# A change to a kernel

A Trainium2 kernel in raw Bass. Each change is traced through the code before it is run; then its result is given, and at the end why.

## The inputs

From the reference program:

~~~python
kernel_name = 'mk_vit_tower_cls_d1_tok_img512_d41d87'
~~~

The reference program's inputs, by name, type and shape:

~~~text
x: float32 [16, 32, 32, 29]
cls_tok: float32 [1, 1, 512]
L0_tok_W: float32 [29, 512]
L0_attn_log_lambda: float32 [128]
L0_attn_B: float32 [128, 512]
L0_attn_C: float32 [512, 128]
L0_attn_log_dt: float32 []
L0_ffn_Wa: float32 [3, 160, 160]
L0_ffn_ba: float32 [3, 160]
L0_ffn_Ws: float32 [3, 160, 160]
L0_ffn_bs: float32 [3, 160]
~~~

## The kernel

This version passes the check below. Parts that the changes do not touch are left out, as marked.

~~~python
import math
from contextlib import ExitStack
import numpy as np
import concourse.bass as bass
from concourse import mybir
F32 = mybir.dt.float32
F32R = mybir.dt.float32r
ALU = mybir.AluOpType
ACT = mybir.ActivationFunctionType
AX = mybir.AxisListType
def position_table(seq_len, d_model):
    position = np.arange(seq_len, dtype=np.float32)[:, None]
    div_term = np.exp(np.arange(0, d_model, 2, dtype=np.float32) * (-math.log(10000.0) / d_model))
    pe = np.zeros((seq_len, d_model), dtype=np.float32)
    pe[:, 0::2] = np.sin(position * div_term)
    pe[:, 1::2] = np.cos(position * div_term)
    return pe
def after(eng, sem, count):
    if isinstance(count, int) and count <= 0:
        return
    eng.wait_ge(sem, count)
SU_CENTRED, SU_BW, SU_CLSVE, SU_CLSN, SU_PARTS, SU_PE, SU_VAR, SU_CLST, SU_FFN, SU_CLSU, SU_ALL = (
    6, 7, 10, 15, 19, 27, 28, 29, 30, 31, 32)
TS_W, TS_C, TS_R, TS_PE, TS_CLST, TS_FFN, TS_CLSU, TS_CLSH = 1, 2, 3, 3, 12, 13, 14, 15
SA_ROOT, SA_C, SA_EXP, SA_FFN = 3, 4, 10, 17
IDENT, CONSTS = 4, 17
def pe_copied(k):
    return SA_C + 1 + k if k < 4 else SA_EXP + 1 + k - 4
def vit_layer(nc, x, cls_tok, tok_w, log_lambda, B, C, log_dt, Wa, ba, Ws, bs, pe, out):
    P = 128
    BATCH, GRID_H, GRID_W, F = x.shape
    D = tok_w.shape[1]
    NS = B.shape[0]
    TOK = GRID_H * GRID_W
    TPG = 4
    GT = TPG * P
    TILES = TOK // P
    GROUPS = BATCH * TOK // GT
    DC = D // P
    BLK = 32
    NB = P // BLK
    RG = NS + BLK
    GE = Wa.shape[1]
    REM = GE - P
    EPS = 1e-5
    HALF = 0.5
    NIB_A, OPC_ADD, ALU_LO, OP_START = 0, 25, 16, 10
    IN_OP = OP_START + OPC_ADD
    X_OP = 80 + OPC_ADD
    FIELDS, NIB = 4, 16
    YC = X_OP + 2
    RESULT = 100
    OUT_LO, CARRY = 128, 160
    NFEAT = 9
    KF = 2 * 2 * NFEAT
    MAGIC = 1.5 * 2.0 ** 23
# ... lines 57 to 60 left out
    with ctx:
        def sb(name, shape, dt=F32):
            return ctx.enter_context(nc.sbuf_tensor(name, shape, dt))
        def sem(name):
            return ctx.enter_context(nc.semaphore(name))
# ... lines 66 to 72 left out
        inv_decay = sb("inv_decay", [P, TILES, NS])
        w_x = sb("w_x", [P, D], F32R)
        r_x = sb("r_x", [P, RG], F32R)
        CT = sb("CT", [P, D])
# ... lines 77 to 85 left out
        hot = sb("hot", [P, NIB])
# ... lines 87 to 95 left out
        BW = sb("BW", [P, DC, RG])
# ... lines 97 to 132 left out
        sd1 = sb("sd1", [P, TPG])
        rs1 = sb("rs1", [P, 4, TPG])
        state_raw = sb("state_raw", [P, TPG, NS])
        state_in = sb("state_in", [P, TPG, NS])
        carry = sb("carry", [P, 2, TPG])
        stateT = sb("stateT", [P, 2, GT])
# ... lines 139 to 146 left out
        y = sb("y", [P, TPG, YC])
        first_hit = sb("first_hit", [P, TPG, FIELDS, NIB])
        hit_max = sb("hit_max", [P, TPG, FIELDS])
        hit_pos = sb("hit_pos", [P, TPG, FIELDS])
        marks = sb("marks", [P, TPG, 3])
        both = sb("both", [P, TPG, 2])
        masks = sb("masks", [P, 2, TPG, 2])
        active = sb("active", [P, 2, TPG])
        feat = sb("feat", [P, TPG, NFEAT], F32R)
        feat_rows = sb("feat_rows", [P, TPG, P], F32R)
        featT = sb("featT", [KF, GT], F32R)
        hid1 = sb("hid1", [P, 5, GT])
        hid2 = sb("hid2", [P, 3, GT])
        y3T = sb("y3T", [3 * REM, GT])
        y3m = sb("y3m", [P, TPG, 6])
        res = sb("res", [P, TPG, 3])
        res_c = sb("res_c", [P, TPG, 2])
        res_up = sb("res_up", [P, TPG, 2])
        res_int = sb("res_int", [P, TPG, 2])
        is_hot = sb("is_hot", [P, TPG, 2, NIB])
        is_hot2 = sb("is_hot2", [P, TPG, 2, NIB])
        carry_out = sb("carry_out", [P, TPG])
        o_sb = sb("o_sb", [P, 2, TPG, D])
        bank = [ctx.enter_context(nc.psum_tensor(f"bank{n}", [P, 512], F32)) for n in range(8)]
        ps_T, ps_small, ps_state, ps_scan = bank[0], bank[1], bank[2], bank[3]
        ps_h, ps_f = bank[4:6], bank[6:8]
        u3 = ps_state[:, 0:3 * RG].rearrange("p (c k) -> p c k", c=3)
        u1 = ps_small[:, 0:RG].unsqueeze(1)
        ps_y = ps_small[:, 0:TPG * 6].rearrange("p (c k) -> p c k", c=TPG)
        ld_b, ld_w, ld_c, ld_lam, ld_cls = (sem(n) for n in ("ld_b", "ld_w", "ld_c", "ld_lam", "ld_cls"))
        ld_pe = [sem(f"ld_pe{n}") for n in range(TILES // 2)]
        ld_f1, ld_f0, ld_f3 = sem("ld_f1"), sem("ld_f0"), sem("ld_f3")
        zeroed = sem("zeroed")
        const_step = sem("const_step")
        su_v = sem("su_v")
        su_a = sem("su_a")
# ... lines 183 to 190 left out
        u_ready, var_read, state_read = sem("u_ready"), sem("var_read"), sem("state_read")
        v1 = [sem(f"v1_{n}") for n in range(8)]
        sd1_ready = sem("sd1_ready")
        state_scaled, scan_ready, carry_ready, stateT_ready = sem("state_scaled"), sem("scan_ready"), sem("carry_ready"), sem("stateT_ready")
        h_ready = [sem(f"h_ready{c}") for c in range(TPG)]
        h_added = [sem(f"h_added{c}") for c in range(TPG)]
# ... lines 197 to 205 left out
        y3_parts, y3_copied, y3_ready = sem("y3_parts"), sem("y3_copied"), sem("y3_ready")
        p3 = [sem(f"p3_{n}") for n in range(8)]
        o_scaled, o_done = sem("o_scaled"), sem("o_done")
        o_stored = [sem("o_stored0"), sem("o_stored1")]
        block = ctx.enter_context(nc.Block())
        def load_x(eng, g, row, par):
            after(eng, x_split, g - 2)
            after(eng, v1[1], g - 2)
            eng.dma_start(x_in[:, par, :, :], xf[bass.ds(row, GT), :].rearrange("(c p) f -> p c f", p=P)
                          ).then_inc(x_loaded[par], 16)
        def store(eng, g, b, half, par):
            after(eng, o_done, g + 1)
            eng.dma_start(out[b, 1 + half * GT:1 + (half + 1) * GT, :].rearrange("(c p) d -> p c d", p=P),
                          o_sb[:, par, :, :]).then_inc(o_stored[par], 16)
        @block.sync
        def _(sp):
            sp.dma_start(B_sb[:, :], B).then_inc(ld_b, 16)
            sp.wait_ge(zeroed, 1)
            for n in range(NB):
                sp.dma_start(W4[n * BLK:n * BLK + F, :], tok_w).then_inc(ld_w, 16)
            for c in range(0, TILES, 2):
                sp.dma_start(pe_sb[:, c:c + 2, :], pe[c * P:(c + 2) * P, :].rearrange("(c p) d -> p c d", p=P)
                             ).then_inc(ld_pe[c // 2], 16)
            sp.dma_start(cls_sb[:, :], cls_tok[0, :, :].to_broadcast([P, D])).then_inc(ld_cls, 16)
            load_x(sp, 1, 0, 1)
            load_x(sp, 2, GT, 0)
            sp.wait_ge(zeroed, 4)
            for m, (w, bb) in enumerate(pipes):
                sp.dma_start(top1[:, m, :], w[1, 0:P, :]).then_inc(ld_f1, 16)
                sp.dma_start(bot1[:, m, :], w[1, P:GE, :]).then_inc(ld_f1, 16)
                sp.dma_start(top0[:, m, :], w[0, 0:P, :]).then_inc(ld_f0, 16)
                sp.dma_start(bias_main[:, :, m:m + 1], bb[0:2, 0:P].rearrange("l (p o) -> p l o", o=1),
                             allow_slow_non_contiguous=True).then_inc(ld_f0, 16)
            for q in range(2):
                for m, (w, bb) in enumerate(pipes):
                    r = slice(REM * (2 * q + m), REM * (2 * q + m + 1))
                    sp.dma_start(diag1[r, r], w[1, P:GE, P:GE]).then_inc(ld_f1, 16)
                    sp.dma_start(rem0[r, :], w[0, P:GE, :]).then_inc(ld_f0, 16)
                    sp.dma_start(bias_rem[r, :].unsqueeze(2), bb[0:2, P:GE].rearrange("l (p o) -> p l o", o=1),
                                 allow_slow_non_contiguous=True).then_inc(ld_f0, 16)
            for m, (w, bb) in enumerate(pipes):
                for o, row, q in ((0, RESULT, 0), (1, RESULT, 1), (2, RESULT + 1, 1)):
                    col = 2 * o + m
                    r = slice(REM * (2 * q + m), REM * (2 * q + m + 1))
                    sp.dma_start(w3[:, q, col:col + 1], w[2, row, 0:P].unsqueeze(1),
                                 allow_slow_non_contiguous=True).then_inc(ld_f3, 16)
                    sp.dma_start(w3[r, 2, col:col + 1], w[2, row, P:GE].unsqueeze(1),
                                 allow_slow_non_contiguous=True).then_inc(ld_f3, 16)
                    sp.dma_start(b3[col:col + 1, :], bb[2, row:row + 1].unsqueeze(0)).then_inc(ld_f3, 16)
            load_x(sp, 3, 2 * GT, 1)
            load_x(sp, 4, 3 * GT, 0)
            sp.wait_ge(o_done, 1)
            sp.dma_start(out[:, 0, :], o_sb[0:BATCH, 0, 0, :]).then_inc(o_stored[0], 16)
            load_x(sp, 5, 4 * GT, 1)
            store(sp, 1, 0, 0, 1)
            load_x(sp, 6, 5 * GT, 0)
            store(sp, 2, 0, 1, 0)
            with sp.Fori(1, BATCH - 2) as b:
                for half in range(2):
                    load_x(sp, 2 * b + 5 + half, (2 * b + 4 + half) * GT, 1 - half)
                    store(sp, 2 * b + 1 + half, b, half, 1 - half)
            store(sp, GROUPS - 3, BATCH - 2, 0, 1)
            store(sp, GROUPS - 2, BATCH - 2, 1, 0)
            store(sp, GROUPS - 1, BATCH - 1, 0, 1)
            store(sp, GROUPS, BATCH - 1, 1, 0)
            sp.wait_ge(o_stored[1], 16 * BATCH)
            sp.wait_ge(o_stored[0], 16 * (BATCH + 1))
        @block.gpsimd
        def _(pool):
            g = nc.gpsimd
            g.memset(W4[:, :], 0.0).then_inc(zeroed, 1)
            g.memset(ident[:, :], 0.0).then_inc(const_step, 1)
            g.memset(tri[:, :], 1.0).then_inc(const_step, 1)
            g.memset(diag1[:, :], 0.0).then_inc(zeroed, 1)
            g.memset(w3[:, :, :], 0.0).then_inc(zeroed, 1)
            g.memset(b3[:, :], 0.0).then_inc(zeroed, 1)
            pool.wait_ge(const_step, 2)
            g.affine_select(out=ident[:, :], in_=ident[:, :], compare_op=ALU.not_equal, fill=1.0, base=0,
                            pattern=[[-1, P]], channel_multiplier=1).then_inc(const_step, 1)
            g.affine_select(out=tri[:, :], in_=tri[:, :], compare_op=ALU.is_ge, fill=0.0, base=0,
                            pattern=[[1, P]], channel_multiplier=-1).then_inc(const_step, 1)
            imp = dict(allow_small_or_imprecise_dtypes=True)
            g.iota(t_row[:, :], pattern=[[1, TOK]], base=1, channel_multiplier=0, **imp).then_inc(const_step, 1)
            g.iota(t_col[:, :], pattern=[[P, TILES]], base=1, channel_multiplier=1, **imp).then_inc(const_step, 1)
            g.iota(nib_w[:, :, :], pattern=[[0, FIELDS], [-1, NIB]], base=NIB, channel_multiplier=0, **imp).then_inc(const_step, 1)
            g.iota(hot[:, :], pattern=[[1, NIB]], base=0, channel_multiplier=0, **imp).then_inc(const_step, 1)
            g.memset(x_parts[:, :, :, :, :].bitcast(F32), 0.0).then_inc(const_step, 1)
            g.memset(zf[:, :, :, :], 0.0).then_inc(const_step, 1)
            g.memset(spread1[:, :, :], 0.0).then_inc(const_step, 1)
            g.memset(ones4[:, :], 1.0).then_inc(const_step, 1)
            g.memset(feat_rows[:, :, :].bitcast(F32), 0.0).then_inc(const_step, 1)
            g.memset(pick3[:, :], 0.0).then_inc(const_step, 1)
            for k in range(3):
                pool.wait_ge(const_step, CONSTS - 3 + k)
                g.affine_select(out=pick3[:, :], in_=pick3[:, :], compare_op=ALU.not_equal, fill=1.0, base=-REM * k,
                                pattern=[[-1, 6]], channel_multiplier=1).then_inc(const_step, 1)
            pool.wait_ge(const_step, CONSTS)
            def split_x(n, par):
                after(pool, x_loaded[par], 16 * n["load"])
                after(pool, xT_ready, n["g"] - 2)
                parts, xin = x_parts[:, par, :, :, :], x_in[:, par, :, :]
                g.tensor_tensor(parts[:, :, 0, 0:F], xin, ones4[:, :].unsqueeze(2).to_broadcast([P, TPG, F]), ALU.mult).then_inc(x_hi, 1)
                g.tensor_copy(parts[:, :, 2, 0:F], xin).then_inc(x_hi, 1)
                after(pool, x_hi, 2 * n["g"])
                g.tensor_tensor(parts[:, :, 1, 0:F], xin, parts[:, :, 0, 0:F].bitcast(F32), ALU.subtract)
                g.tensor_tensor(parts[:, :, 3, 0:F], xin, parts[:, :, 0, 0:F].bitcast(F32), ALU.subtract
                                ).then_inc(x_split, 1)
            pool.wait_ge(su_a, 2)
            g.tensor_scalar(ld_col[:, :], ll_col[:, 0:1], ll_col[:, 1:2], -1.0, ALU.mult, ALU.mult).then_inc(clip_step, 1)
            g.tensor_scalar(ld_row[:, :], ll_row[:, :], ll_col[:, 1:2], -1.0, ALU.mult, ALU.mult).then_inc(clip_step, 1)
            pool.wait_ge(clip_step, 2)
            for c in range(TILES):
                g.tensor_scalar(inv_decay[:, c, :], ld_row[:, :], t_col[:, c:c + 1], -30.0, ALU.mult, ALU.max
                                ).then_inc(clip_step, 1)
            g.tensor_scalar(decayT[:, :], t_row[:, :], ld_col[:, 0:1], -30.0, ALU.mult, ALU.max).then_inc(clip_step, 1)
            pool.wait_ge(clip_step, 3 + TILES)
            g.tensor_scalar(inv_decay[:, :, :], inv_decay[:, :, :], 0.0, None, ALU.min).then_inc(clip_step, 1)
            g.tensor_scalar(decayT[:, :], decayT[:, :], 0.0, None, ALU.min).then_inc(clip_step, 1)
            split_x(dict(g=1, load=1), 1)
            split_x(dict(g=2, load=1), 0)
            pool.wait_ge(su_a, SA_EXP)
            g.tensor_scalar(inv_decay[:, :, :], inv_decay[:, :, :], 1e6, None, ALU.min).then_inc(decay_ready, 1)
            split_x(dict(g=3, load=2), 1)
            split_x(dict(g=4, load=2), 0)
            with pool.Fori(1, BATCH - 1) as b:
                for half in range(2):
                    split_x(dict(g=2 * b + 3 + half, load=b + 2), 1 - half)
        @block.scalar
        def _(act):
            a = nc.scalar
            act.dma_start(ll_col[:, 0:1], log_lambda.unsqueeze(1)).then_inc(ld_lam, 16)
            act.dma_start(ll_row[:, :], log_lambda.unsqueeze(0).to_broadcast([P, NS])).then_inc(ld_lam, 16)
            act.dma_start(ll_col[:, 1:2], log_dt.unsqueeze(0).to_broadcast([P, 1])).then_inc(ld_lam, 16)
            act.dma_start(C_sb[:, :, :], C.rearrange("(c p) n -> p c n", p=P)).then_inc(ld_c, 16)
            act.wait_ge(ld_lam, 48)
            a.activation(ll_col[:, :], ll_col[:, :], ACT.Exp).then_inc(su_a, 1)
            a.activation(ll_row[:, :], ll_row[:, :], ACT.Exp).then_inc(su_a, 1)
            act.wait_ge(su_v, SU_CLSVE)
            a.activation(cls_sd[:, :], cls_ve[:, :], ACT.Sqrt).then_inc(su_a, 1)
            act.wait_ge(su_t, TS_C)
            a.copy(CT[:, :], bank[3][:, :]).then_inc(su_a, 1)
            for c in range(TILES):
                if c == 4:
                    act.wait_ge(clip_step, 5 + TILES)
                    a.activation(decayT[:, :], decayT[:, :], ACT.Exp).then_inc(su_a, 1)
                    a.activation(inv_decay[:, :, :], inv_decay[:, :, :], ACT.Exp, scale=-1.0).then_inc(su_a, 1)
                act.wait_ge(su_tp, c + 1)
                if c >= 2:
# ... lines 354 to 359 left out
            def copy_featT(s):
                n = P if isinstance(s, int) and s == 0 else GT
                act.wait_ge(featT_ready, s + 1)
                a.copy(featT[:, 0:n], ps_T[0:KF, 0:n]).then_inc(featT_copied, 1)
            def relu(s, k):
                n = P if isinstance(s, int) and s == 0 else GT
                act.wait_ge(f_ready[k], s + 1)
                dst = hid1[:, k, 0:n] if k < 5 else hid2[:, k - 5, 0:n]
                a.activation(dst, ps_f[k % 2][:, 0:n], ACT.Relu, bias=bias_rem[:, 1:2] if k == 7 else 0.0
                             ).then_inc(f_relu[k], 1)
            def copy_y3T(s):
                n = P if isinstance(s, int) and s == 0 else GT
                act.wait_ge(y3_parts, s + 1)
                a.activation(y3T[:, 0:n], ps_small[0:3 * REM, 0:n], ACT.Identity, bias=b3[:, 0:1]).then_inc(y3_copied, 1)
            def copy_xT(g, par):
                act.wait_ge(xT_ready, g)
                after(act, h_ready[TPG - 1], g - 2)
                a.copy(xT[:, par, :], ps_T[:, :]).then_inc(xT_copied, 1)
            def sqrt1(g):
                act.wait_ge(v1[3], g)
                a.activation(sd1[:, :], ve1[:, :], ACT.Sqrt).then_inc(sd1_ready, 1)
            def sqrt2(g, nt):
                act.wait_ge(ve2_ready, g + 1)
                a.activation(sd2[:, 0:nt], ve2[:, 0:nt], ACT.Sqrt).then_inc(sd2_ready, 1)
            def scale_out(s, par, tiles, nstore, last):
                act.wait_ge(scale_ready, s + 1)
                after(act, o_stored[par], 16 * nstore)
                for c in tiles:
                    ins = a.activation(o_sb[:, par, c, :], h1[:, par, c, :], ACT.Identity,
                                       bias=out_bias[:, par, c:c + 1], scale=out_scale[:, par, c:c + 1])
                if last:
                    ins.then_inc(o_scaled, 1)
            def step(s, par, nstore, x_part=True, early=True, mid=True):
                cls = isinstance(s, int) and s == 0
                relu(s, 0)
                relu(s, 1)
                relu(s, 2)
                relu(s, 3)
                if early:
                    sqrt1(s + 2)
                relu(s, 4)
                scale_out(s, par, range(1 if cls else 2), nstore, cls)
                if mid:
                    sqrt2(s + 1, TPG)
                relu(s, 5)
                if not cls:
                    scale_out(s, par, range(2, TPG), nstore, True)
                relu(s, 6)
                if x_part:
                    copy_xT(s + 3, 1 - par)
                relu(s, 7)
                if mid:
                    copy_featT(s + 1)
                copy_y3T(s)
# ... lines 414 to 431 left out
        def _(dve):
            v = nc.vector
            done = [0]
            def su(ins):
                done[0] += 1
                ins.then_inc(su_v, 1)
                dve.wait_ge(su_v, done[0])
# ... lines 439 to 517 left out
            assert done[0] == SU_CLSU
            def u_1(g, tile0):
                dve.wait_ge(u_ready, g)
                v.tensor_tensor(q_prod[:, 0:3, :], u3[:, :, NS:NS + F], pe_var[:, tile0:tile0 + 3, 0:F], ALU.add)
                v.tensor_tensor(q_prod[:, 3:4, :], u1[:, :, NS:NS + F], pe_var[:, tile0 + 3:tile0 + 4, 0:F], ALU.add
                                ).then_inc(var_read, 1)
            def u_2(g, par):
                dve.wait_ge(var_read, g)
                v.tensor_tensor(q_prod[:, :, :], q_prod[:, :, :], x_in[:, par, :, :], ALU.mult).then_inc(v1[1], 1)
            def u_3(g):
                dve.wait_ge(v1[1], g)
                v.reduce_sum(q_sum[:, :], q_prod[:, :, :], axis=AX.X).then_inc(v1[0], 1)
            def u_4(g, tile0):
                dve.wait_ge(v1[0], g)
                v.scalar_tensor_tensor(ve1[:, :], q_sum[:, :], 1.0 / D, var_pe[:, tile0:tile0 + TPG, 1], ALU.mult, ALU.add
                                       ).then_inc(v1[2], 1)
            def u_5(g):
                dve.wait_ge(v1[2], g)
                v.tensor_scalar(ve1[:, :], ve1[:, :], 0.0, EPS, ALU.max, ALU.add).then_inc(v1[3], 1)
            def u_state(g, tile0):
                v.tensor_tensor(state_raw[:, 3:4, :], u1[:, :, 0:NS], pe_state[:, tile0 + 3:tile0 + 4, :], ALU.add)
                v.tensor_tensor(state_raw[:, 0:3, :], u3[:, :, 0:NS], pe_state[:, tile0:tile0 + 3, :], ALU.add
                                ).then_inc(state_read, 1)
            def newton(k, sems, n, t, sd, ve, nt):
                if k:
                    dve.wait_ge(sems[k - 1], n)
                if k == 0:
                    ins = v.reciprocal(t[:, 0, 0:nt], sd)
                elif k == 1:
                    ins = v.tensor_tensor(t[:, 1, 0:nt], t[:, 0, 0:nt], t[:, 0, 0:nt], ALU.mult)
                elif k == 2:
                    ins = v.scalar_tensor_tensor(t[:, 2, 0:nt], t[:, 1, 0:nt], -0.5, ve, ALU.mult, ALU.mult)
                else:
                    ins = v.scalar_tensor_tensor(t[:, 3, 0:nt], t[:, 2, 0:nt], 1.5, t[:, 0, 0:nt], ALU.add, ALU.mult)
                ins.then_inc(sems[k], 1)
            def newton1(k, g):
                if k == 0:
                    dve.wait_ge(sd1_ready, g)
                newton(k, v1[4:8], g, rs1, sd1[:, :], ve1[:, :], TPG)
            def newton2(k, g, nt):
                if k == 0:
                    dve.wait_ge(sd2_ready, g + 1)
                newton(k, v2[0:4], g + 1, rs2, sd2[:, 0:nt], ve2[:, 0:nt], nt)
            def u_scale(g, tile0):
                dve.wait_ge(v1[7], g)
                after(dve, scan_ready, g - 1)
                for c in range(TPG):
                    ins = v.scalar_tensor_tensor(state_in[:, c, :], state_raw[:, c, :], rs1[:, 3, c:c + 1],
                                                 inv_decay[:, tile0 + c, :], ALU.mult, ALU.mult)
                ins.then_inc(state_scaled, 1)
            def early_b(g, par, tile0):
                start = carry_cls[:, 0:1] if par else carry[:, 1, TPG - 1:TPG]
                after(dve, h_ready[TPG - 1], g - 2)
                dve.wait_ge(scan_ready, g)
                v.tensor_tensor_scan(carry[:, par, :], ones4[:, :], ps_scan[:, P - 1:GT:P], start, ALU.mult, ALU.add
                                     ).then_inc(carry_ready, 1)
                for c in range(TPG):
                    if c == 1:
                        dve.wait_ge(carry_ready, g)
                    ins = v.scalar_tensor_tensor(stateT[:, par, c * P:(c + 1) * P], ps_scan[:, c * P:(c + 1) * P],
                                                 start if c == 0 else carry[:, par, c - 1:c],
                                                 decayT[:, (tile0 + c) * P:(tile0 + c + 1) * P], ALU.add, ALU.mult)
                ins.then_inc(stateT_ready, 1)
            def h_add(g, par, tile0, c):
                if c == 0:
                    after(dve, o_scaled, g - 1)
                dve.wait_ge(h_ready[c], g)
                v.tensor_tensor(h1[:, par, c, :], ps_h[c % 2][:, :], pe_sb[:, tile0 + c, :], ALU.add
                                ).then_inc(h_added[c], 1)
            def h_bn(g, par, c):
                dve.wait_ge(h_added[c], g)
                ins = v.bn_stats(st2[:, c, :], h1[:, par, c, :])
                if c == TPG - 1:
                    ins.then_inc(h_stat, 1)
            def h_aggregate(g, nt):
                v.memset(feat[:, 0:nt, NFEAT - 1:NFEAT].bitcast(F32), 1.0)
                for c in range(nt):
                    ins = v.bn_aggr(mv2[:, c, :], st2[:, c, :])
                ins.then_inc(v2[4], 1)
            def h_eps(g, nt):
                dve.wait_ge(v2[4], g + 1)
                v.tensor_scalar(ve2[:, 0:nt], mv2[:, 0:nt, 1], EPS, None, ALU.add).then_inc(ve2_ready, 1)
            def h_norm(g, par, nt):
                T = slice(0, nt)
                dve.wait_ge(v2[3], g + 1)
                v.tensor_scalar(out_scale[:, par, T], rs2[:, 3, T], 1.0, None, ALU.add)
                v.scalar_tensor_tensor(out_bias[:, par, T], mv2[:, T, 0], -1.0, rs2[:, 3, T], ALU.mult, ALU.mult
                                       ).then_inc(scale_ready, 1)
            def h_y(g, par, nt):
                for c in range(nt):
                    ins = v.tensor_scalar(y[:, c, :], h1[:, par, c, 0:YC], mv2[:, c, 0:1], rs2[:, 3, c:c + 1],
                                          ALU.subtract, ALU.mult)
                ins.then_inc(y_done, 1)
            def features(g, par, nt):
                n, T = g + 1, slice(0, nt)
                dve.wait_ge(y_done, n)
                fields = y[:, T, ALU_LO:ALU_LO + FIELDS * NIB]
                weights = nib_w[:, :, :].rearrange("p f k -> p (f k)").unsqueeze(1).to_broadcast([P, nt, FIELDS * NIB])
                v.scalar_tensor_tensor(first_hit[:, T, :, :].rearrange("p c f k -> p c (f k)"), fields, HALF, weights,
                                       ALU.is_gt, ALU.mult).then_inc(hits_done, 1)
                v.tensor_scalar(marks[:, T, :], y[:, T, 0:3], HALF, None, ALU.is_gt).then_inc(marks_done, 1)
                v.tensor_copy(feat[:, T, 4:8:2], y[:, T, X_OP:X_OP + 2]).then_inc(op_hi_done, 1)
                dve.wait_ge(hits_done, n)
                v.reduce_max(hit_max[:, T, :], first_hit[:, T, :, :], axis=AX.X).then_inc(max_done, 1)
                dve.wait_ge(marks_done, n)
                v.tensor_tensor(both[:, T, :], marks[:, T, 1:3], marks[:, T, 0:1].to_broadcast([P, nt, 2]), ALU.mult
                                ).then_inc(both_done, 1)
                dve.wait_ge(op_hi_done, n)
                v.tensor_tensor(feat[:, T, 5:8:2], y[:, T, X_OP:X_OP + 2], feat[:, T, 4:8:2].bitcast(F32), ALU.subtract)
                dve.wait_ge(max_done, n)
                v.tensor_scalar(hit_pos[:, T, :], hit_max[:, T, :], -1.0, float(NIB), ALU.mult, ALU.add
                                ).then_inc(pos_done, 1)
                dve.wait_ge(both_done, n)
                v.tensor_copy(masks[:, par, T, 0], both[:, T, 0])
                v.tensor_tensor(masks[:, par, T, 1], both[:, T, 1], both[:, T, 0], ALU.is_gt).then_inc(masks_done, 1)
                dve.wait_ge(pos_done, n)
                v.scalar_tensor_tensor(feat[:, T, 0:4], hit_max[:, T, :], 0.0, hit_pos[:, T, :], ALU.is_gt, ALU.mult
                                       ).then_inc(feat_done, 1)
                dve.wait_ge(masks_done, n)
                v.tensor_tensor(active[:, par, T], masks[:, par, T, 0], masks[:, par, T, 1], ALU.add)
                dve.wait_ge(feat_done, n)
                after(dve, featT_ready, g)
                for m in range(2):
                    ins = v.tensor_tensor(
                        feat_rows[:, T, m * KF // 2:(m + 1) * KF // 2].rearrange("p c (d f) -> p c d f", d=2),
                        feat[:, T, :].bitcast(F32).unsqueeze(2).to_broadcast([P, nt, 2, NFEAT]),
                        masks[:, par, T, m:m + 1].unsqueeze(3).to_broadcast([P, nt, 2, NFEAT]), ALU.mult)
                ins.then_inc(rows_ready, 1)
            def k_step(k, s, par, nt):
                n, T = s + 1, slice(0, nt)
                if k == 0:
                    dve.wait_ge(y3_ready, n)
                    ins = v.tensor_tensor(y3m[:, T, :].rearrange("p c (o m) -> p c o m", m=2),
                                          ps_y[:, T, :].rearrange("p c (o m) -> p c o m", m=2),
                                          masks[:, par, T, :].unsqueeze(2).to_broadcast([P, nt, 3, 2]), ALU.mult)
                    ins.then_inc(p3[0], 1)
                    return
                dve.wait_ge(p3[k - 1], n)
                if k == 1:
                    ins = v.tensor_tensor(res[:, T, :], y3m[:, T, 0:6:2], y3m[:, T, 1:6:2], ALU.add)
                elif k == 2:
                    ins = v.tensor_scalar(res_c[:, T, :], res[:, T, 0:2], 0.0, float(NIB - 1), ALU.max, ALU.min)
                elif k == 3:
                    v.tensor_scalar(carry_out[:, T], res[:, T, 2], HALF, None, ALU.is_gt)
                    ins = v.tensor_scalar(res_up[:, T, :], res_c[:, T, :], MAGIC, None, ALU.add)
                elif k == 4:
                    ins = v.tensor_scalar(res_int[:, T, :], res_up[:, T, :], -MAGIC, None, ALU.add)
                elif k == 5:
                    ins = v.tensor_tensor(is_hot[:, T, :, :],
                                          hot[:, :].unsqueeze(1).unsqueeze(1).to_broadcast([P, nt, 2, NIB]),
                                          res_int[:, T, :].unsqueeze(3).to_broadcast([P, nt, 2, NIB]), ALU.is_equal)
                elif k == 6:
                    ins = v.scalar_tensor_tensor(is_hot2[:, T, :, :].rearrange("p c o k -> p c (o k)"),
                                                 is_hot[:, T, :, :].rearrange("p c o k -> p c (o k)"), 2.0,
                                                 active[:, par, T].unsqueeze(2).to_broadcast([P, nt, 2 * NIB]),
                                                 ALU.mult, ALU.mult)
                else:
                    dve.wait_ge(o_scaled, n)
                    lo = o_sb[:, par, T, OUT_LO:CARRY]
                    v.tensor_tensor(lo, lo, is_hot2[:, T, :, :].rearrange("p c o k -> p c (o k)"), ALU.add)
                    hi = o_sb[:, par, T, CARRY]
                    v.tensor_tensor(hi, hi, carry_out[:, T], ALU.add).then_inc(o_done, 1)
                    return
                ins.then_inc(p3[k], 1)
            def step(s, par, early=True, mid=True):
                cls = isinstance(s, int) and s == 0
                nt_before = 1 if isinstance(s, int) and s == 1 else TPG
                mt, et, mp = TPG * par, TPG * (1 - par), 1 - par
                k = lambda n: None if cls else k_step(n, s - 1, 1 - par, nt_before)
                if not mid:
                    for n in range(8):
                        k(n)
                    return
                g = s + 2
                h_add(s + 1, mp, mt, 0)
                k(0)
                h_add(s + 1, mp, mt, 1)
                k(1)
                h_bn(s + 1, mp, 0)
                if early:
                    u_1(g, et)
                k(2)
                if early:
                    u_2(g, par)
                k(3)
                h_add(s + 1, mp, mt, 2)
                if early:
                    u_3(g)
                    u_state(g, et)
                    u_4(g, et)
                k(4)
                h_bn(s + 1, mp, 1)
                if early:
                    u_5(g)
                h_add(s + 1, mp, mt, 3)
                k(5)
                h_bn(s + 1, mp, 2)
                k(6)
                if early:
                    newton1(0, g)
                k(7)
                if early:
                    newton1(1, g)
                h_bn(s + 1, mp, 3)
                if early:
                    newton1(2, g)
                dve.wait_ge(h_stat, s + 1)
                h_aggregate(s + 1, TPG)
                if early:
                    newton1(3, g)
                h_eps(s + 1, TPG)
                if early:
                    u_scale(g, et)
                for n in range(4):
                    newton2(n, s + 1, TPG)
                h_norm(s + 1, mp, TPG)
                h_y(s + 1, mp, TPG)
                if early:
                    early_b(g, par, et)
                features(s + 1, mp, TPG)
            u_1(1, 0)
            u_2(1, 1)
            u_3(1)
            u_4(1, 0)
            u_5(1)
            u_state(1, 0)
            for n in range(4):
                newton1(n, 1)
            dve.wait_ge(decay_ready, 1)
            u_scale(1, 0)
            dve.wait_ge(su_t, TS_CLSH)
            su(v.tensor_tensor(h1[:, 0, 0, :], bank[4][:, :], cls_sb[:, :], ALU.add))
            assert done[0] == SU_ALL
            v.bn_stats(st2[:, 0, :], h1[:, 0, 0, :]).then_inc(h_aggr, 1)
            dve.wait_ge(h_aggr, 1)
            h_aggregate(0, 1)
            h_eps(0, 1)
            for n in range(4):
                newton2(n, 0, 1)
            h_norm(0, 0, 1)
            h_y(0, 0, 1)
            features(0, 0, 1)
            early_b(1, 1, 0)
            step(0, 0)
            step(1, 1)
            step(2, 0)
            with dve.Fori(1, BATCH - 1) as b:
                step(2 * b + 1, 1)
                step(2 * b + 2, 0)
            step(GROUPS - 1, 1, early=False)
            step(GROUPS, 0, early=False, mid=False)
            for n in range(8):
                k_step(n, GROUPS, 0, TPG)
        @block.tensor
        def _(pe_):
            t = nc.tensor
            tile = lambda c: slice(c * P, (c + 1) * P)
            count = [0]
            def su(ins):
                count[0] += 1
                ins.then_inc(su_t, 1)
            pe_.wait_ge(const_step, IDENT)
            pe_.wait_ge(su_v, SU_CENTRED)
            for c in range(DC):
                t.transpose(bank[0][:, tile(c)], B_sb[:, tile(c)], ident[:, :])
            for c in range(DC):
                ins = t.transpose(bank[1][:, tile(c)], W4c[:, tile(c)], ident[:, :])
# ... lines 785 to 836 left out
            def early_x(g, par):
                pe_.wait_ge(x_split, g)
                after(pe_, featT_copied, g - 2)
                for c in range(TPG):
                    ins = t.transpose(ps_T[:, tile(c)], x_parts[:, par, c, :, :].rearrange("p n k -> p (n k)").bitcast(F32),
                                      ident[:, :])
                ins.then_inc(xT_ready, 1)
            def early_u(g, par):
                pe_.wait_ge(xT_copied, g)
                after(pe_, state_read, g - 1)
                after(pe_, p3[0], g - 2)
                for c in range(TPG):
                    ins = t.matmul(u3[:, c, :] if c < 3 else ps_small[:, 0:RG], xT[:, par, tile(c)], r_x[:, :],
                                   start=True, stop=True)
                ins.then_inc(u_ready, 1)
            def early_s(g):
                pe_.wait_ge(state_scaled, g)
                after(pe_, stateT_ready, g - 1)
                for c in range(TPG):
                    ins = t.matmul(ps_scan[:, tile(c)], state_in[:, c, :], tri[:, :], start=True, stop=True)
                ins.then_inc(scan_ready, 1)
            def mid_h(g, par, c):
                if c == 0:
                    pe_.wait_ge(stateT_ready, g)
                if c >= 2:
                    pe_.wait_ge(h_added[c - 2], g)
                else:
                    after(pe_, h_added[c + 2], g - 1)
                t.matmul(ps_h[c % 2][:, :], xT[:, par, tile(c)], w_x[:, :], start=True, stop=False)
                t.matmul(ps_h[c % 2][:, :], stateT[:, par, tile(c)], CT[:, :], start=False, stop=True
                         ).then_inc(h_ready[c], 1)
            def back_f(s, nt):
                pe_.wait_ge(rows_ready, s + 1)
                after(pe_, xT_copied, min(s + 2, GROUPS) if isinstance(s, int) else s + 2)
                for c in range(nt):
                    ins = t.transpose(ps_T[:, tile(c)], feat_rows[:, c, :].bitcast(F32),
                                      ident[:, :])
                ins.then_inc(featT_ready, 1)
            def bank_free(s, k):
                if k >= 2:
                    pe_.wait_ge(f_relu[k - 2], s + 1)
                else:
                    after(pe_, f_relu[k + 6], s)
            def back_1(s, k, n):
                if k == 0:
                    pe_.wait_ge(featT_copied, s + 1)
                bank_free(s, k)
                t.matmul(ps_f[k % 2][:, 0:n], w_feat[:, k, :], featT[:, 0:n], start=True, stop=True).then_inc(f_ready[k], 1)
            def back_2(s, q, n):
                k = 5 + q
                bank_free(s, k)
                o = ps_f[k % 2][:, 0:n]
                t.matmul(o, w_feat[:, k, :], featT[:, 0:n], start=True, stop=False)
                for m in range(2):
                    t.matmul(o, w2_main[:, m, :], hid1[:, 2 * q + m, 0:n], start=False, stop=False)
                pe_.wait_ge(f_relu[4], s + 1)
                t.matmul(o, w2_rem_main[:, q, :], hid1[:, 4, 0:n], start=False, stop=True).then_inc(f_ready[k], 1)
            def back_2r(s, n):
                bank_free(s, 7)
                o = ps_f[1][:, 0:n]
                t.matmul(o, w2_rem[:, :], hid1[:, 4, 0:n], start=True, stop=False)
                for k in range(4):
                    ins = t.matmul(ps_f[1][REM * k:REM * (k + 1), 0:n], w2_main_rem[:, k % 2, :], hid1[:, k, 0:n],
                                   start=False, stop=True)
                ins.then_inc(f_ready[7], 1)
            def back_3(s, n, early_g):
                pe_.wait_ge(f_relu[7], s + 1)
                after(pe_, state_read, early_g)
                after(pe_, p3[0], s)
                for k in range(3):
                    ins = t.matmul(ps_small[REM * k:REM * (k + 1), 0:n], w3[:, k, :], hid2[:, k, 0:n], start=True, stop=True)
                ins.then_inc(y3_parts, 1)
            def back_4(s, nt):
                pe_.wait_ge(y3_copied, s + 1)
                for c in range(nt):
                    ins = t.matmul(ps_y[:, c, :], y3T[:, tile(c)], pick3[:, :], start=True, stop=True)
                ins.then_inc(y3_ready, 1)
            def step(s, par, x_part=True, early=True, mid=True):
                cls = isinstance(s, int) and s == 0
                n = P if cls else GT
                if mid:
                    mid_h(s + 1, 1 - par, 0)
                if not cls:
                    back_4(s - 1, 1 if isinstance(s, int) and s == 1 else TPG)
                if mid:
                    mid_h(s + 1, 1 - par, 1)
                back_1(s, 0, n)
                back_1(s, 1, n)
                if early:
                    early_u(s + 2, par)
                if mid:
                    mid_h(s + 1, 1 - par, 2)
                back_1(s, 2, n)
                back_1(s, 3, n)
                if mid:
                    mid_h(s + 1, 1 - par, 3)
                back_1(s, 4, n)
                back_2(s, 0, n)
                if early:
                    early_s(s + 2)
                back_2(s, 1, n)
                if x_part:
                    early_x(s + 3, 1 - par)
                back_2r(s, n)
                if mid:
                    back_f(s + 1, TPG)
                back_3(s, n, s + 2 if early else GROUPS)
            early_x(1, 1)
            early_u(1, 1)
            pe_.wait_ge(su_v, SU_CLSU)
            pe_.wait_ge(su_a, SA_FFN)
            su(t.matmul(bank[4][:, :], stateT_cls[:, :], CT[:, :], start=True, stop=True))
            assert count[0] == TS_CLSH
            early_s(1)
            early_x(2, 0)
            pe_.wait_ge(su_v, SU_ALL)
            pe_.wait_ge(ld_f3, 16 * 18)
            back_f(0, 1)
            step(0, 0)
            step(1, 1)
            step(2, 0)
            with pe_.Fori(1, BATCH - 2) as b:
                step(2 * b + 1, 1)
                step(2 * b + 2, 0)
            step(GROUPS - 3, 1)
            step(GROUPS - 2, 0, x_part=False)
            step(GROUPS - 1, 1, x_part=False, early=False)
            step(GROUPS, 0, x_part=False, early=False, mid=False)
            back_4(GROUPS, TPG)
_INS = ["x", "cls_tok", "L0_tok_W", "L0_attn_log_lambda", "L0_attn_B", "L0_attn_C", "L0_attn_log_dt",
        "L0_ffn_Wa", "L0_ffn_ba", "L0_ffn_Ws", "L0_ffn_bs"]
def kernel(**inputs):
    import concourse.bacc as bacc
    from concourse.bass_utils import run_bass_kernel_spmd
    nc = bacc.Bacc("TRN2", target_bir_lowering=False, num_devices=1)
    arrays, args = {}, []
    def give(name, a):
        arrays[name] = a
        args.append(nc.dram_tensor(name, a.shape, mybir.dt.from_np(a.dtype), kind="ExternalInput").ap())
    for name in _INS:
        a = np.ascontiguousarray(inputs[name])
        give(f"in_{name}", a.reshape(1) if a.ndim == 0 else a)
    batch, height, width, _ = arrays["in_x"].shape
    d_model = arrays["in_L0_tok_W"].shape[1]
    give("pe", position_table(height * width, d_model))
    out = nc.dram_tensor("out", (batch, height * width + 1, d_model), F32, kind="ExternalOutput").ap()
    vit_layer(nc, *args, out)
    r = run_bass_kernel_spmd(nc, [arrays], core_ids=[0])
    return r.results[0]["out"]
~~~

## The check

Each version is built for the chip and then run in the instruction-level simulator with its race detector on. The run must end, and the outputs must be finite and agree with the reference within bounds. A version can fail by a data race, a semaphore race, a deadlock, NaN or inf, wrong values, a read of memory that it has not written, or a refusal by the build. The simulator fills memory that was never written with NaN and refuses most reads of bytes that still belong to an earlier tile. The race detector takes semaphore waits and drains, with what follows from them, as order. Queue order serves between TensorE's matmuls and transposes, except in the row-tile case below; on another engine it does not order a compute instruction's write after an earlier compute instruction's read, whatever the distance. It also counts as data races, when nothing orders them, two engines on one PSUM bank and 32-partition quadrant, reads included; two matmuls from different row tiles of one tiling mode into one bank and quadrant; and two Pool instructions in which different Q7 cores both read or both write the same 16 partitions, the cores being counted from each operand's start partition. A wait on an engine's compute instruction covers its earlier compute instructions. Most reads of SBUF or PSUM bytes last written under another tensor's name are refused, padding included.

## Change 1, to the kernel above

~~~diff
--- before.py
+++ after.py
@@ -164,6 +164,7 @@
         res_up = sb("res_up", [P, TPG, 2])
         res_int = sb("res_int", [P, TPG, 2])
         is_hot = sb("is_hot", [P, TPG, 2, NIB])
+        active2 = sb("active2", [P, TPG])
         is_hot2 = sb("is_hot2", [P, TPG, 2, NIB])
         carry_out = sb("carry_out", [P, TPG])
         o_sb = sb("o_sb", [P, 2, TPG, D])
@@ -327,9 +328,31 @@
             g.tensor_scalar(inv_decay[:, :, :], inv_decay[:, :, :], 1e6, None, ALU.min).then_inc(decay_ready, 1)
             split_x(dict(g=3, load=2), 1)
             split_x(dict(g=4, load=2), 0)
-            with pool.Fori(1, BATCH - 1) as b:
+            def write_result(s, par, nt):
+                n, T = s + 1, slice(0, nt)
+                pool.wait_ge(p3[4], n)
+                g.tensor_tensor(is_hot[:, T, :, :], hot[:, :].unsqueeze(1).unsqueeze(1).to_broadcast([P, nt, 2, NIB]),
+                                res_int[:, T, :].unsqueeze(3).to_broadcast([P, nt, 2, NIB]), ALU.is_equal)
+                g.tensor_tensor(active2[:, T], active[:, par, T], active[:, par, T], ALU.add).then_inc(p3[5], 1)
+                pool.wait_ge(p3[5], n)
+                g.tensor_tensor(is_hot2[:, T, :, :].rearrange("p c o k -> p c (o k)"),
+                                is_hot[:, T, :, :].rearrange("p c o k -> p c (o k)"),
+                                active2[:, T].unsqueeze(2).to_broadcast([P, nt, 2 * NIB]), ALU.mult).then_inc(p3[6], 1)
+                pool.wait_ge(p3[6], n)
+                pool.wait_ge(o_scaled, n)
+                lo, hi = o_sb[:, par, T, OUT_LO:CARRY], o_sb[:, par, T, CARRY]
+                g.tensor_tensor(lo, lo, is_hot2[:, T, :, :].rearrange("p c o k -> p c (o k)"), ALU.add)
+                g.tensor_tensor(hi, hi, carry_out[:, T], ALU.add).then_inc(o_done, 1)
+            write_result(0, 0, 1)
+            split_x(dict(g=5, load=3), 1)
+            write_result(1, 1, TPG)
+            split_x(dict(g=6, load=3), 0)
+            with pool.Fori(2, BATCH - 1) as b:
                 for half in range(2):
+                    write_result(2 * b - 2 + half, half, TPG)
                     split_x(dict(g=2 * b + 3 + half, load=b + 2), 1 - half)
+            for n in range(GROUPS - 4, GROUPS + 1):
+                write_result(n, n % 2, TPG)
         @block.scalar
         def _(act):
             a = nc.scalar
@@ -558,13 +581,14 @@
                 if k == 0:
                     dve.wait_ge(sd2_ready, g + 1)
                 newton(k, v2[0:4], g + 1, rs2, sd2[:, 0:nt], ve2[:, 0:nt], nt)
-            def u_scale(g, tile0):
-                dve.wait_ge(v1[7], g)
-                after(dve, scan_ready, g - 1)
-                for c in range(TPG):
-                    ins = v.scalar_tensor_tensor(state_in[:, c, :], state_raw[:, c, :], rs1[:, 3, c:c + 1],
-                                                 inv_decay[:, tile0 + c, :], ALU.mult, ALU.mult)
-                ins.then_inc(state_scaled, 1)
+            def u_scale(g, tile0, c):
+                if c == 0:
+                    dve.wait_ge(v1[7], g)
+                    after(dve, scan_ready, g - 1)
+                ins = v.scalar_tensor_tensor(state_in[:, c, :], state_raw[:, c, :], rs1[:, 3, c:c + 1],
+                                             inv_decay[:, tile0 + c, :], ALU.mult, ALU.mult)
+                if c == TPG - 1:
+                    ins.then_inc(state_scaled, 1)
             def early_b(g, par, tile0):
                 start = carry_cls[:, 0:1] if par else carry[:, 1, TPG - 1:TPG]
                 after(dve, h_ready[TPG - 1], g - 2)
@@ -634,6 +658,7 @@
                 v.scalar_tensor_tensor(feat[:, T, 0:4], hit_max[:, T, :], 0.0, hit_pos[:, T, :], ALU.is_gt, ALU.mult
                                        ).then_inc(feat_done, 1)
                 dve.wait_ge(masks_done, n)
+                after(dve, o_done, g - 1)
                 v.tensor_tensor(active[:, par, T], masks[:, par, T, 0], masks[:, par, T, 1], ALU.add)
                 dve.wait_ge(feat_done, n)
                 after(dve, featT_ready, g)
@@ -658,26 +683,11 @@
                 elif k == 2:
                     ins = v.tensor_scalar(res_c[:, T, :], res[:, T, 0:2], 0.0, float(NIB - 1), ALU.max, ALU.min)
                 elif k == 3:
+                    after(dve, o_done, s)
                     v.tensor_scalar(carry_out[:, T], res[:, T, 2], HALF, None, ALU.is_gt)
                     ins = v.tensor_scalar(res_up[:, T, :], res_c[:, T, :], MAGIC, None, ALU.add)
-                elif k == 4:
+                else:
                     ins = v.tensor_scalar(res_int[:, T, :], res_up[:, T, :], -MAGIC, None, ALU.add)
-                elif k == 5:
-                    ins = v.tensor_tensor(is_hot[:, T, :, :],
-                                          hot[:, :].unsqueeze(1).unsqueeze(1).to_broadcast([P, nt, 2, NIB]),
-                                          res_int[:, T, :].unsqueeze(3).to_broadcast([P, nt, 2, NIB]), ALU.is_equal)
-                elif k == 6:
-                    ins = v.scalar_tensor_tensor(is_hot2[:, T, :, :].rearrange("p c o k -> p c (o k)"),
-                                                 is_hot[:, T, :, :].rearrange("p c o k -> p c (o k)"), 2.0,
-                                                 active[:, par, T].unsqueeze(2).to_broadcast([P, nt, 2 * NIB]),
-                                                 ALU.mult, ALU.mult)
-                else:
-                    dve.wait_ge(o_scaled, n)
-                    lo = o_sb[:, par, T, OUT_LO:CARRY]
-                    v.tensor_tensor(lo, lo, is_hot2[:, T, :, :].rearrange("p c o k -> p c (o k)"), ALU.add)
-                    hi = o_sb[:, par, T, CARRY]
-                    v.tensor_tensor(hi, hi, carry_out[:, T], ALU.add).then_inc(o_done, 1)
-                    return
                 ins.then_inc(p3[k], 1)
             def step(s, par, early=True, mid=True):
                 cls = isinstance(s, int) and s == 0
@@ -685,56 +695,53 @@
                 mt, et, mp = TPG * par, TPG * (1 - par), 1 - par
                 k = lambda n: None if cls else k_step(n, s - 1, 1 - par, nt_before)
                 if not mid:
-                    for n in range(8):
+                    for n in range(5):
                         k(n)
                     return
                 g = s + 2
                 h_add(s + 1, mp, mt, 0)
                 k(0)
+                h_bn(s + 1, mp, 0)
+                k(1)
                 h_add(s + 1, mp, mt, 1)
-                k(1)
-                h_bn(s + 1, mp, 0)
+                k(2)
                 if early:
                     u_1(g, et)
-                k(2)
+                k(3)
                 if early:
                     u_2(g, par)
-                k(3)
                 h_add(s + 1, mp, mt, 2)
+                k(4)
                 if early:
                     u_3(g)
                     u_state(g, et)
                     u_4(g, et)
-                k(4)
                 h_bn(s + 1, mp, 1)
                 if early:
                     u_5(g)
                 h_add(s + 1, mp, mt, 3)
-                k(5)
                 h_bn(s + 1, mp, 2)
-                k(6)
                 if early:
                     newton1(0, g)
-                k(7)
+                h_bn(s + 1, mp, 3)
                 if early:
                     newton1(1, g)
-                h_bn(s + 1, mp, 3)
-                if early:
-                    newton1(2, g)
                 dve.wait_ge(h_stat, s + 1)
                 h_aggregate(s + 1, TPG)
                 if early:
+                    newton1(2, g)
+                h_eps(s + 1, TPG)
+                if early:
                     newton1(3, g)
-                h_eps(s + 1, TPG)
-                if early:
-                    u_scale(g, et)
                 for n in range(4):
+                    if early:
+                        u_scale(g, et, n)
                     newton2(n, s + 1, TPG)
                 h_norm(s + 1, mp, TPG)
                 h_y(s + 1, mp, TPG)
+                features(s + 1, mp, TPG)
                 if early:
                     early_b(g, par, et)
-                features(s + 1, mp, TPG)
             u_1(1, 0)
             u_2(1, 1)
             u_3(1)
@@ -744,7 +751,8 @@
             for n in range(4):
                 newton1(n, 1)
             dve.wait_ge(decay_ready, 1)
-            u_scale(1, 0)
+            for c in range(TPG):
+                u_scale(1, 0, c)
             dve.wait_ge(su_t, TS_CLSH)
             su(v.tensor_tensor(h1[:, 0, 0, :], bank[4][:, :], cls_sb[:, :], ALU.add))
             assert done[0] == SU_ALL
@@ -766,7 +774,7 @@
                 step(2 * b + 2, 0)
             step(GROUPS - 1, 1, early=False)
             step(GROUPS, 0, early=False, mid=False)
-            for n in range(8):
+            for n in range(5):
                 k_step(n, GROUPS, 0, TPG)
         @block.tensor
         def _(pe_):
@@ -932,12 +940,12 @@
                     mid_h(s + 1, 1 - par, 3)
                 back_1(s, 4, n)
                 back_2(s, 0, n)
-                if early:
-                    early_s(s + 2)
                 back_2(s, 1, n)
                 if x_part:
                     early_x(s + 3, 1 - par)
                 back_2r(s, n)
+                if early:
+                    early_s(s + 2)
                 if mid:
                     back_f(s + 1, TPG)
                 back_3(s, n, s + 2 if early else GROUPS)
~~~

### Trace

1. The hunks in order.
 - `active2` [P, TPG] is added, 16 bytes per partition.
 - Pool gains `write_result`: it reads `hot`, `res_int`, `active`, `carry_out`, writes `is_hot`, `active2`, `is_hot2`, `o_sb`, and increments `p3[5]`, `p3[6]`, `o_done`. Its loop now starts at 2, with two calls peeled before and five after.
 - `u_scale` is split by c; `state_scaled` comes at c=3.
 - `features` waits on `o_done` at g-1 before writing `active`.
 - `k_step` keeps k=0..4, and k=3 waits on `o_done` at s.
 - DVE `step` is reordered: bn, h_add, newton1 and u_scale interleaved, `features` before `early_b`.
 - The prologue calls `u_scale` four times; the epilogue runs five k steps.
 - PE: `early_s` moves behind `back_2r`.

2. Pool trip counts. TILES covers two groups per image, so GROUPS = 2·BATCH. Peeled calls are s=0 (nt=1) and s=1. The loop's b=2 gives s=2,3 with splits g=7,8, load 4. The last b=BATCH-2 gives s=GROUPS-6, GROUPS-5 and splits GROUPS-1, GROUPS. The tail runs GROUPS-4..GROUPS. Every s appears once; splits 5 and 6 are peeled with load=3, matching the old b=1. Parity: s=2b-2+half uses par=half, and the tail uses n%2. `o_done` ends at GROUPS+1, which the last store needs.

3. Are operands legal on Pool? All are SBUF fp32 starting at partition 0, none in PSUM, so each Q7 core keeps to its own 16 partitions. The old `is_equal` patterns are reused unchanged. The doubling of `active` replaces the constant 2.0, and `is_hot * (2*active)` equals `(is_hot*2)*active` for these small exact values. The Trainium skill does not list which comparisons Pool's `tensor_tensor` takes; the GPSIMD page only describes it as a general elementwise operation. A small residual risk remains.

4. Pool read-after-write. `is_hot` and `active2` are followed by `p3[5]` and a wait for n, which covers the earlier instruction too. `is_hot2` is followed by `p3[6]` and its wait. The inputs `res_int`, `carry_out` and `active` were written on DVE before or at k=4, covered by `pool.wait_ge(p3[4], n)`. `hot` was Pool's, covered by the wait on CONSTS. `o_sb` comes from ACT, covered by `o_scaled` ≥ n. The `lo` columns 128..159 and `hi` column 160 are disjoint. The store waits for `o_done` on the second add, which covers the first.

5. Does Pool overwrite a buffer still being read? `is_hot2` is read by the lo add of s-1 and rewritten at s. Pool has no direct wait on that add. But DVE's k=3 of s has `after(dve, o_done, s)`, which means `write_result(s-1)` finished; k=4 follows and raises `p3[4]` to s+1, which Pool awaits. The path closes. `is_hot` and `active2` close the same way, also through `p3[6]`.

6. DVE writes against Pool reads. `carry_out` at k=3 and `res_int` at k=4 are both behind `o_done` ≥ s. `res_up` was read by k=4 of s-1; `write_result(s-1)` waited on that `p3[4]`, so it is ordered. `active[par]` at group g was last read by `write_result(g-2)`, whose increment makes `o_done` g-1, exactly the wait. For g=0 and 1 the count is not positive and nothing is read earlier in that half.

7. Deadlock through the new waits? In DVE step s, `features(s+1)` needs `write_result(s-1)`.
 - That needs k=4 of s-1 (earlier in this step), `o_scaled` ≥ s (ACT step s-1), and on the Pool queue `split_x(s+3)`.
 - The split needs `xT_ready` ≥ s+1 (PE step s-2) and load s+3.
 - The load needs `x_split` and `v1[1]` ≥ s+1 (`u_2` in DVE step s-1). On SP it stands behind `store(s-2)`, needing `write_result(s-2)`, which precedes the split on Pool.
 
 First trips: step 1 needs `write_result(0)`, behind splits 3 and 4; load 4 needs `v1[1]` ≥ 2 from step 0, present. Load 5 needs `o_done` ≥ 1, and split 5 follows `write_result(0)`. Load 6 follows store 1, needing `write_result(1)`, which precedes split 6. At the end k=3 of GROUPS needs `write_result(GROUPS-1)`, whose k=4 ran in the last step. No cycle.

8. ACT's side. `scale_out(s)` needs the store of s-2, hence k=4 in DVE step s-1 and no work of ACT step s. That store's preceding load s+2 needs only `x_split` and `v1[1]` ≥ s. The printed lines omit how `nstore` is passed; its count is not touched by this change.

9. PE with `early_s` moved. Before it stand `back_2`, `early_x` and `back_2r`, which need ACT relus; `back_2r` needs `f_relu[5]`, which stands behind `sqrt2` on ACT, hence `h_eps`. On DVE, within a step `h_eps` precedes every `u_scale` call; nothing up to `features` needs scan g. Then `early_s(s+2)` needs `state_scaled`, and its `stateT_ready` ≥ s+1 came from the previous `early_b`. `back_f(s+1)` needs `rows_ready`, from `features`, now before `early_b`. `early_b` needs `scan_ready`, issued before `back_f`. Nothing circles. `u_scale` needs only scan g-1.

10. Does moving `features` or `early_b` expose a DVE reuse? The last column of `feat` is set to 1.0 in the next step; `back_f` waits for `rows_ready`, and next `h_ready` follows it on PE, so this write is ordered. `y` is rewritten behind the same chain. The overwrite of `carry` is ordered by `scan_ready` g, which had `stateT_ready` g-1. `state_raw` and `rs1` row 3 were read by u_scale g-1, which precedes `state_scaled`, then scan g-1, already awaited by the previous `early_b`.

11. DVE reads in the new order. `u_state` precedes the `v1[2]` increment, so `v1[7]` covers it. Each newton stage waits on its predecessor whatever lies between. `h_bn(0)` overwrites `st2` after the previous `v2[4]` wait. `h_bn(3)` still raises `h_stat`, last of four. k=1 still waits `p3[0]`. `h_add(2)` needs `mid_h` 2, which needs only `h_added[0]`; `early_u` before it needs `p3[0]` from k=0, issued earlier.

12. PSUM. `early_s` still writes bank 3 after `stateT_ready` g-1, so DVE's reads are complete. Bank 1 passes between `early_u`, `back_3` and `back_4` under unchanged `state_read`, `p3[0]` and `y3_copied` waits. The h banks are handed back by `h_added`.

13. Semaphores. `p3[5]`, `p3[6]` and `o_done` are now incremented only by Pool, each once per group in order; no printed DVE increment of them remains. The 16-byte growth is negligible.

14. Weighing: no fault found. The riskiest access is Pool's rewrite of `is_hot2` against its own previous add, closed by `after(dve, o_done, s)` at k=3 followed by `pool.wait_ge(p3[4], n)`. What remains is Pool's acceptance of `is_equal` and the unprinted lines. The forecast is a pass.

Verdict before the run: it passes the check (chance of passing: 86 in 100).

### Result

The version was refused by the build.

~~~text
AssertionError: tensor_tensor on nc.gpsimd: is_equal with in0 dt.float32, in1 dt.float32 and out dt.float32 has no Pool-engine datapath: with a floating-point out the Pool engine runs only pow, or add, subtract and mult on floating-point inputs (neuron-cc: NCC_IBIR766 "the Pool engine only supports pow/add/subtract/mult for float TensorTensor", or NCC_IXCG966 / NCC_IXCG083 when in0 is a 32- or 64-bit integer); use nc.vector.tensor_tensor
  line 991, in kernel: vit_layer(nc, *args, out)
  line 274, in vit_layer: @block.gpsimd
  line 346, in _: write_result(0, 0, 1)
  line 334, in write_result: g.tensor_tensor(is_hot[:, T, :, :], hot[:, :].unsqueeze(1).unsqueeze(1).to_broadcast([P, nt, 2, NIB]),
~~~

## Trying a fix

The message refuses the first instruction of `write_result(0, 0, 1)`: with float32 inputs and output, a Pool `tensor_tensor` takes pow, add, subtract and mult, not `is_equal`. The change moved the comparison of `hot` with `res_int` from DVE's k=5 to `g.tensor_tensor`. Step 3 named this as a residual risk, but forecast acceptance. The other `tensor_tensor` calls of `write_result` use add and mult. The repair puts the comparison on an engine that takes it in this form and must still order Pool behind it. DVE ran it before, with one instruction; on Pool it would need more than one. DVE's k=5 then raises `p3[5]`, so Pool needs its own counts: `p3[6]` after `active2`, and the now unused `p3[7]` after `is_hot2`. Both runs of five k steps become six.

~~~diff
--- before.py
+++ after.py
@@ -331,13 +331,11 @@
             def write_result(s, par, nt):
                 n, T = s + 1, slice(0, nt)
-                pool.wait_ge(p3[4], n)
-                g.tensor_tensor(is_hot[:, T, :, :], hot[:, :].unsqueeze(1).unsqueeze(1).to_broadcast([P, nt, 2, NIB]),
-                                res_int[:, T, :].unsqueeze(3).to_broadcast([P, nt, 2, NIB]), ALU.is_equal)
-                g.tensor_tensor(active2[:, T], active[:, par, T], active[:, par, T], ALU.add).then_inc(p3[5], 1)
                 pool.wait_ge(p3[5], n)
+                g.tensor_tensor(active2[:, T], active[:, par, T], active[:, par, T], ALU.add).then_inc(p3[6], 1)
+                pool.wait_ge(p3[6], n)
                 g.tensor_tensor(is_hot2[:, T, :, :].rearrange("p c o k -> p c (o k)"),
                                 is_hot[:, T, :, :].rearrange("p c o k -> p c (o k)"),
-                                active2[:, T].unsqueeze(2).to_broadcast([P, nt, 2 * NIB]), ALU.mult).then_inc(p3[6], 1)
-                pool.wait_ge(p3[6], n)
+                                active2[:, T].unsqueeze(2).to_broadcast([P, nt, 2 * NIB]), ALU.mult).then_inc(p3[7], 1)
+                pool.wait_ge(p3[7], n)
                 pool.wait_ge(o_scaled, n)
                 lo, hi = o_sb[:, par, T, OUT_LO:CARRY], o_sb[:, par, T, CARRY]
@@ -687,6 +685,10 @@
                     v.tensor_scalar(carry_out[:, T], res[:, T, 2], HALF, None, ALU.is_gt)
                     ins = v.tensor_scalar(res_up[:, T, :], res_c[:, T, :], MAGIC, None, ALU.add)
+                elif k == 4:
+                    ins = v.tensor_scalar(res_int[:, T, :], res_up[:, T, :], -MAGIC, None, ALU.add)
                 else:
-                    ins = v.tensor_scalar(res_int[:, T, :], res_up[:, T, :], -MAGIC, None, ALU.add)
+                    ins = v.tensor_tensor(is_hot[:, T, :, :],
+                                          hot[:, :].unsqueeze(1).unsqueeze(1).to_broadcast([P, nt, 2, NIB]),
+                                          res_int[:, T, :].unsqueeze(3).to_broadcast([P, nt, 2, NIB]), ALU.is_equal)
                 ins.then_inc(p3[k], 1)
             def step(s, par, early=True, mid=True):
@@ -696,5 +698,5 @@
                 k = lambda n: None if cls else k_step(n, s - 1, 1 - par, nt_before)
                 if not mid:
-                    for n in range(5):
+                    for n in range(6):
                         k(n)
                     return
@@ -717,4 +719,5 @@
                     u_state(g, et)
                     u_4(g, et)
+                k(5)
                 h_bn(s + 1, mp, 1)
                 if early:
@@ -775,5 +778,5 @@
             step(GROUPS - 1, 1, early=False)
             step(GROUPS, 0, early=False, mid=False)
-            for n in range(5):
+            for n in range(6):
                 k_step(n, GROUPS, 0, TPG)
         @block.tensor
~~~

Pool keeps only add and mult there. DVE rewrites `is_hot` and `res_int` behind k=3's wait on `o_done`, which follows the earlier Pool read of `is_hot` and, through Pool's wait on `p3[5]`, the earlier k=5's read of `res_int`; Pool's wait on `p3[5]` also covers `is_hot`, `carry_out` and `active`. Each of `p3[5]`, `p3[6]` and `p3[7]` rises once per group. k=5 waits only on k=4, so it adds no cycle. The remaining risk is a second fault that the refused build hid, chiefly in the reordered DVE and PE steps; a pass is likelier. Chance of passing: 84 in 100.

The patched version passed the check.

The run confirms that no other fault that this check finds stood behind the refusal, the reordered DVE and PE steps included; the patched version was not run on a chip. The patch cures the fault for the check. It gives up one part of the change: the comparison runs on DVE again, once per group. The doubling, the product and both adds into `o_sb` stay on Pool. No hunk was tested alone.

## Why change 1 failed

The rule comes from the message: what a Pool `tensor_tensor` may compute depends on the operation together with the dtypes, and a comparison with a floating-point output is outside it. `hot`, `res_int` and `is_hot` all come from `sb(...)` with the default `F32`. Order and values play no part in such a refusal. Before the change the same comparison was issued through `v.tensor_tensor`, and that engine protected it, since the quoted limit is Pool's.

On a chip. The build refuses this version, so no program exists and nothing reaches a chip.

The trace in hindsight. Step 3 went wrong. It asked "Are operands legal on Pool?" and checked memory space, dtype, start partition and access pattern, but did not settle the pair of operation and dtype. It wrote "The old `is_equal` patterns are reused unchanged". The access patterns carried over from `v.tensor_tensor` to `g.tensor_tensor`, but the engine's permission for the operation did not. Step 14 carried the gap on: its "no fault found" is false, and it ranked Pool's rewrite of `is_hot2` as the riskiest access. Steps 3 and 14 both kept Pool's acceptance of the comparison only as a residual risk.

The printed code gave a clue. The Pool `tensor_tensor` calls in `split_x` use only `ALU.mult` and `ALU.subtract`. Pool's `ALU.max` and `ALU.min` stand in `tensor_scalar`, and its `ALU.not_equal` and `ALU.is_ge` in `affine_select`, which are other instructions. So no Pool `tensor_tensor` printed before the change vouched for a comparison. That clue alone does not prove a refusal; the rule itself does.

The trip counts and parities of step 2 and the `o_done` paths of steps 5 and 6 hold. The patched version still rests on them, with Pool's wait now on `p3[5]` in place of `p3[4]`.

To carry over. When a change moves an elementwise instruction from VectorE to Pool, check the ALU operation together with the instruction and its dtypes: by this message a Pool `tensor_tensor` with a floating-point output allows only pow, or add, subtract and mult on floating-point inputs, so an fp32 `is_equal` in that form is refused on Pool, and the message points to VectorE's `tensor_tensor` for it.
